# A change to a kernel

A Trainium2 kernel in raw Bass. Each change is traced through the code before it is run; then its result is given, and at the end why.

## The inputs

The reference program's inputs, by name, type and shape:

~~~text
x: float32 [100000, 64]
src: int32 [25000]
dst: int32 [25000]
edge_attr_2: float32 [25000, 2]
edge_weight: float32 [25000]
L0_gnn_W1: float32 [192, 64]
L0_gnn_b1: float32 [64]
L0_gnn_g1: float32 [64]
L0_gnn_be1: float32 [64]
L0_gnn_W2: float32 [64, 64]
L0_gnn_b2: float32 [64]
L0_gnn_g2: float32 [64]
L0_gnn_be2: float32 [64]
L0_gnn_W3: float32 [64, 64]
L0_gnn_b3: float32 [64]
L0_gnn_g3: float32 [64]
L0_gnn_be3: float32 [64]
L0_gnn_W4: float32 [64, 64]
L0_gnn_b4: float32 [64]
L0_gnn_g4: float32 [64]
L0_gnn_be4: float32 [64]
L1_gnn_Wf1: float32 [130, 64]
L1_gnn_bf1: float32 [64]
L1_gnn_Ws1: float32 [130, 64]
L1_gnn_bs1: float32 [64]
L1_gnn_gamma1: float32 [64]
L1_gnn_beta1: float32 [64]
L1_gnn_Wf2: float32 [130, 64]
L1_gnn_bf2: float32 [64]
L1_gnn_Ws2: float32 [130, 64]
L1_gnn_bs2: float32 [64]
L1_gnn_gamma2: float32 [64]
L1_gnn_beta2: float32 [64]
~~~

## The kernel

This version passes the check below. Parts that the changes do not touch are left out, as marked.

~~~python
import concourse.bass as bass
from concourse import mybir
from contextlib import ExitStack
F32 = mybir.dt.float32
BF16 = mybir.dt.bfloat16
I32 = mybir.dt.int32
ALU = mybir.AluOpType
ACT = mybir.ActivationFunctionType
AX = mybir.AxisListType
N, E, D = 100000, 25000, 64
P = 125
NCOL, ECOL = N // P, E // P
GC = 8
W = GC * D
GT = 4
EG = ECOL // GT
Q = 4
BW = Q * W
NBATCH = NCOL // (GC * Q)
STREAM = [(NBATCH + 1) // 2, NBATCH // 2]
TURNS = STREAM[0] + 1
SPARE = 2 * P
ZC = 2 * (TURNS - 1)
ZR = 31 * ZC
NT = 128 * ZR
EPS = 1e-5
LAYERS = 4
STEPS = 2 * LAYERS
BLK = 32
NB = NCOL // BLK
KA, KB = 112, P - 112
MAGIC = float(0x5F3759DF)
def wait(eng, sem, value):
    if isinstance(value, int) and value <= 0:
        return
    eng.wait_ge(sem, value)
def past(n, k):
    return not isinstance(n, int) or n >= k
def exists(j, u):
    return not isinstance(j, int) or 0 <= j < STREAM[u]
def unit(k, j):
    k, j = (k, j) if k >= 0 else (k + STEPS, j - 1)
    return (k % 2, k // 2, j) if exists(j, k % 2) else None
def nth(l, j, q):
    return Q * LAYERS * j + Q * l + q + 1
class Steps:
    def __init__(self, eng, sem):
        self.eng, self.sem, self.base, self.start, self.count, self.per, self.groups = eng, sem, 0, 0, 0, 0, 0
        self.last = None
    def begin(self, n):
        if self.groups == 1:
            self.per = self.count
        self.groups += 1
        written_out = isinstance(n, int) and isinstance(self.last, int)
        self.last = n
        if isinstance(n, int) and n == 0:
            self.start = self.base
        elif written_out:
            self.start = self.start + self.count
        else:
            self.start = n * self.per + self.base
        self.count = 0
    def phase(self):
        self.base = self.start + self.count
        self.start, self.count, self.groups = self.base, 0, 0
    def __call__(self, ins):
        self.count += 1
        ins.then_inc(self.sem, 1)
        self.eng.wait_ge(self.sem, self.start + self.count)
def by_pairs(eng, total, body, ahead=1):
    body(0, 0)
    body(1, 1)
    end = 2 * ((total - ahead) // 2)
    with eng.Fori(1, end // 2) as h:
        body(2 * h, 0)
        body(2 * h + 1, 1)
    for g in range(end, total):
        body(g, g % 2)
def one_behind(eng, total, front, back):
    def body(g, parity):
        front(g, parity)
        if past(g, 1):
            back(g - 1, 1 - parity)
    by_pairs(eng, total, body)
    back(total - 1, (total - 1) % 2)
def gnn_kernel(nc, x, src, dst, attr, ew, mlp, conv, out, y_tab, x1_tab, agg_tab):
    ctx = ExitStack()
    with ctx:
        def sb(name, shape, dt=F32):
            return ctx.enter_context(nc.sbuf_tensor(name, shape, dt))
        def sem(name):
            return ctx.enter_context(nc.semaphore(name))
        def nodes(t):
            return t[0:N, :].rearrange("(p c) d -> p (c d)", p=P)
        x_v, out_v, y_v, x1_v = nodes(x), nodes(out), nodes(y_tab), nodes(x1_tab)
        agg_v = [nodes(a) for a in agg_tab]
        ident = sb("ident", [128, 128])
        ones = sb("ones", [128, 128])
        ones3 = sb("ones3", [3, 128], BF16)
# ... lines 100 to 112 left out
        b_part = sb("b_part", [3, 3, LAYERS, D], BF16)
        b_rest = sb("b_rest", [3, 2, LAYERS, D])
        b_sel = sb("b_sel", [3, 3, LAYERS, D])
        b_row = sb("b_row", [3, LAYERS, GC, D], BF16)
# ... lines 117 to 142 left out
        vals = v_buf[0:P, 0, :].rearrange("p (b k e d) -> p b k e d", b=2, k=GT, e=2)
        act_e = v_buf[0:P, 1, :].rearrange("p (a k d) -> p a k d", a=4, k=GT)
        area = sb("area", [128, EG * W])
        views = {}
        at = [0]
        def carve(name, n, width):
            views[name] = [area[:, at[0] + k * width:at[0] + (k + 1) * width] for k in range(n)]
            at[0] += n * width
        for name in ("x_even", "y_in", "z_sq", "z_nrm", "h_t", "x_out"):
            carve(name, 2, BW)
        at_m = at[0]
        at[0] = 0
        for name in ("l_x1", "l_a1", "l_a2", "l_xc", "l_sq", "l_a", "l_out"):
            carve(name, 2 if name in ("l_x1", "l_a1", "l_a2", "l_out") else 1, BLK * D)
        assert max(at[0], at_m) <= EG * W
        x_even, y_in, z_sq, z_nrm, h_t, x_out = (
            views[k] for k in ("x_even", "y_in", "z_sq", "z_nrm", "h_t", "x_out"))
        l_x1, l_a1, l_a2, l_xc, l_sq, l_a, l_out = (
            views[k] for k in ("l_x1", "l_a1", "l_a2", "l_xc", "l_sq", "l_a", "l_out"))
        h_keep = area
        blk_s = sb("blk", [128, 2, BLK * D])
        blk = [blk_s[:, k, :] for k in range(2)]
        x_in = [[x_even[u][0:P], e_buf[0:P, 2 * u:2 * u + 2, :].rearrange("p a w -> p (a w)")]
                for u in range(2)]
        x_sq = v_buf[0:P, :, :].rearrange("p a w -> p (a w)")
        x_nrm = [blk[u][0:P] for u in range(2)]
        m_stat = sb("m_stat", [P, 2, 5, 2 * Q * GC])
        OF_LAYER, OF_X = slice(0, Q * GC), slice(Q * GC, 2 * Q * GC)
        zt = sb("zt", [128, W])
        at_t = sb("at_t", [3 * GT, 2, P])
        dve_e = sb("dve_e", [P, 3, GT, D])
        bn_w = sb("bn_w", [P, 10, D])
        f_stat = sb("f_stat", [P, 5, BLK])
        msg = sb("msg", [P, 2, GT, D])
        bn_x = sb("bn_x", [128, 8, 128])
        bn_s = sb("bn_s", [P, 2, 2, D])
        psum = [ctx.enter_context(nc.psum_tensor(f"bank{k}", [128, 512], F32)) for k in range(8)]
        names = """act_step pool_passed w_zero edges_ready w_ready consts iota_done loads_edges loads_w w_copied setup_done zero_tile y_clear agg_clear dve_step
            idx_ready key_ready a_rows0 a_rows1 a_xc a_sq a_hw a_r a_same a_t a_ts a_v a_vals a_sidx a_scattered
            m_x00 m_x01 m_x10 m_x11 m_y0 m_y1 m_mean0 m_mean1 m_xcen0 m_xcen1 m_xsq0 m_xsq1 m_xss0 m_xss1
            m_xrstd0 m_xrstd1 m_xnrm0 m_xnrm1 m_xt0 m_xt1 m_hin0 m_hin1 m_z0 m_z1 m_zsq0 m_zsq1 m_zss0 m_zss1
            m_rstd0 m_rstd1 m_zn0 m_zn1 m_zt0 m_zt1 m_h0 m_h1 m_back0 m_back1 m_out0 m_out1 m_stored0
            m_stored1 pool_step
            c_idx c_slots c_rows0 c_rows1 c_xc c_sq c_hw c_keep c_r c_same c_ht c_zt c_att c_atc c_z c_act c_msg
            c_v c_vals c_sidx c_scattered dve_back d_in0 d_in1 d_used d_gram bn_ready bn_sum bn_done
            f_in0 f_in1 f_mean f_xc f_sq f_a f_out f_stored0 f_stored1""".split()
        S = {name: sem(name) for name in names}
        block = ctx.enter_context(nc.Block())
        def halves(eng, dst_ap, src_ap, done):
            eng.dma_start(dst_ap[0:KA], src_ap[0:KA]).then_inc(done, 16)
            eng.dma_start(dst_ap[KA:P], src_ap[KA:P]).then_inc(done, 16)
        def b8(ap):
            return ap.unsqueeze(2).to_broadcast([ap.shape[0], ap.shape[1], D])
        def cols(ap):
            return ap.rearrange("p (c d) -> p c d", d=D)
        N_ZERO = 16 * ZC
        SETUP_POOL = 5
        N_LOADS_W = 1 + LAYERS * 7 + 2 * (2 * (1 + 2 * GT) + 2)
        D_PER = (32 * (NB - NB // 2), 32 * (NB // 2))
        @block.sync
        def _(sp):
            for e, v in ((0, dst), (1, src)):
                halves(sp, end_i[0:P, e, :], v.rearrange("(p t) -> p t", p=P), S["loads_edges"])
            halves(sp, ew_s[0:P, :], ew.rearrange("(p t) -> p t", p=P), S["loads_edges"])
            halves(sp, at_s[0:P, :, :], attr.rearrange("(p t) k -> p t k", p=P), S["loads_edges"])
            def clear(tab, k, done):
                v = tab.rearrange("(p c) d -> p (c d)", p=128)
                w = ZR // ZC * D
                sp.dma_start(v[:, bass.ds(k * w, w)], zeros[:, :]).then_inc(done, 16)
            sp.wait_ge(S["zero_tile"], 1)
            for k in range(ZC):
                clear(y_tab, k, S["y_clear"])
            sp.wait_ge(S["a_scattered"], 32 * ECOL)
            def batch_cols(j, u):
                return bass.ds((2 * j + u) * BW, BW)
            def load_batch(j, u, jp):
                if past(j, 2):
                    sp.wait_ge(S[f"m_out{u}"], Q * (j - 1))
                halves(sp, x_in[u][jp], x_v[:, batch_cols(j, u)], S[f"m_x{u}{jp}"])
                if past(j, 1):
                    sp.wait_ge(S[f"m_z{u}"], nth(0, j - 1, Q - 1))
                halves(sp, y_in[u], y_v[:, batch_cols(j, u)], S[f"m_y{u}"])
            for u in range(2):
                load_batch(0, u, 0)
            def mlp_turn(j, jp):
                for u in range(2):
                    if exists(j - 1, u):
                        sp.wait_ge(S[f"m_out{u}"], Q * j)
                        halves(sp, x1_v[:, batch_cols(j - 1, u)], x_out[u], S[f"m_stored{u}"])
                    if exists(j + 1, u):
                        load_batch(j + 1, u, 1 - jp)
                if not isinstance(j, int) or j < TURNS - 1:
                    for tab in agg_tab:
                        for k in range(2):
                            clear(tab, 2 * j + k, S["agg_clear"])
            by_pairs(sp, TURNS, mlp_turn, ahead=3)
            for i in range(2):
                sp.wait_ge(S["c_scattered"], 16 * ECOL * (i + 1))
                def agg_block(m, b, i=i):
                    n = i * NB + m
                    if i or not isinstance(m, int) or m >= 2:
                        wait(sp, S["d_used"], n - 1)
                    halves(sp, blk[b], agg_v[i][:, bass.ds(m * BLK * D, BLK * D)], S[f"d_in{b}"])
                by_pairs(sp, NB, agg_block)
            def last_load(m, b):
                if not isinstance(m, int) or m >= 2:
                    sp.wait_ge(S["f_out"], m - 1)
                at_c = m * BLK * D
                halves(sp, l_x1[b], x1_v[:, bass.ds(at_c, BLK * D)], S[f"f_in{b}"])
                halves(sp, l_a1[b], agg_v[0][:, bass.ds(at_c, BLK * D)], S[f"f_in{b}"])
                halves(sp, l_a2[b], agg_v[1][:, bass.ds(at_c, BLK * D)], S[f"f_in{b}"])
            sp.wait_ge(S["bn_done"], 2)
            last_load(0, 0)
            def last_block(m, b):
                if not isinstance(m, int) or m + 1 < NB:
                    last_load(m + 1, 1 - b)
                sp.wait_ge(S["f_out"], m + 1)
                halves(sp, out_v[:, bass.ds(m * BLK * D, BLK * D)], l_out[b], S[f"f_stored{b}"])
            by_pairs(sp, NB, last_block)
            for u in range(2):
                sp.wait_ge(S[f"m_stored{u}"], 32 * STREAM[u])
            sp.wait_ge(S["f_stored0"], 32 * (NB - NB // 2))
            sp.wait_ge(S["f_stored1"], 32 * (NB // 2))
        @block.gpsimd
        def _(pool):
            g = nc.gpsimd
            g.memset(ident[:, :], 0.0).then_inc(S["consts"], 1)
            g.memset(ones[:, :], 1.0).then_inc(S["consts"], 1)
            g.memset(below[:, :, :], 1.0).then_inc(S["consts"], 1)
            g.memset(ones3[:, :], 1.0).then_inc(S["consts"], 1)
            g.memset(e_at[:, :, :, :], 1.0).then_inc(S["consts"], 1)
            pool.wait_ge(S["consts"], SETUP_POOL)
            g.affine_select(out=ident[:, :], in_=ident[:, :], compare_op=ALU.not_equal, fill=1.0, base=0,
                            pattern=[[-1, 128]], channel_multiplier=1).then_inc(S["iota_done"], 1)
            g.affine_select(out=below[:, 1, :], in_=below[:, 1, :], compare_op=ALU.is_gt, fill=0.0, base=0,
# ... lines 278 to 280 left out
            def waits(*pairs):
                for sem_, x in pairs:
                    wait(pool, sem_, x)
                pool.sem_inc(S["pool_passed"], 1)
            def gather(tab, b, e, k, done):
                g.indirect_dma_start(
                    out=rows[:, b, k, e, :], out_offset=None, in_=tab[0:N, :],
                    in_offset=bass.IndirectOffsetOnAxis(ap=g_idx[:, b, e, k:k + 1], axis=0),
                    compute_op=ALU.bypass).then_inc(done, 16)
            def scatter(tab, b, e, k, done):
                g.indirect_dma_start(
                    out=tab[:, :], out_offset=bass.IndirectOffsetOnAxis(ap=s_idx[:, b, e, k:k + 1], axis=0),
                    in_=vals[:, b, k, e, :], in_offset=None, compute_op=ALU.add).then_inc(done, 16)
            def a_gathers(n, b, k):
                for e in range(2):
                    gather(x, b, e, k, S[f"a_rows{b}"])
            for n in range(2):
                pool.wait_ge(S["idx_ready"], n + 1)
                for k in range(GT):
                    a_gathers(n, n, k)
            pool.wait_ge(S["y_clear"], N_ZERO)
            def a_scatters(n, b, k):
                waits((S["a_sidx"], n + 1), (S["a_vals"], GT * n + k + 1),
                      (S["a_scattered"], 32 * (GT * n + k)))
                for e in range(2):
                    scatter(y_tab, b, e, k, S["a_scattered"])
            def a_group(n, b):
                more = not isinstance(n, int) or n + 2 < EG
                if more:
                    waits((S["idx_ready"], n + 3), (S["a_xc"], n + 1))
                for k in range(GT):
                    if more:
                        a_gathers(n + 2, b, k)
                    if past(n, 1):
                        a_scatters(n - 1, 1 - b, k)
# ... lines 316 to 321 left out
                def scaled(o, i_, m, c):
                    return g.tensor_scalar(out=o, in0=i_, scalar1=m, scalar2=c, op0=ALU.mult, op1=ALU.add)
                def times(o, x_, y_):
                    return g.tensor_tensor(out=o, in0=x_, in1=y_, op=ALU.mult)
                def held(ins):
                    step(ins)
                    pool.sem_inc(S["pool_passed"], 1)
# ... lines 329 to 340 left out
            def center(u, j, par):
                pool.wait_ge(S[f"m_mean{u}"], j + 1)
                wait(pool, S[f"m_xt{u}"], Q * j)
                for q in range(Q):
                    c = slice(q * W, (q + 1) * W)
                    g.tensor_tensor(out=cols(x_nrm[u][:, c]), in0=cols(x_in[u][par][:, c]),
                                    in1=b8(m_stat[:, u, 0, q * GC:(q + 1) * GC]), op=ALU.subtract)\
                        .then_inc(S[f"m_xcen{u}"], 1)
            def x_scale(u):
                for q in range(Q):
                    c = slice(q * W, (q + 1) * W)
                    g.tensor_tensor(out=cols(x_nrm[u][:, c]), in0=cols(x_nrm[u][:, c]),
                                    in1=b8(m_stat[:, u, 4, (Q + q) * GC:(Q + q + 1) * GC]), op=ALU.mult)\
                        .then_inc(S[f"m_xnrm{u}"], 1)
# ... lines 355 to 357 left out
            for u in range(2):
                pool.wait_ge(S[f"m_xss{u}"], 1)
                inv_std(m_stat[:, u, 1:5, OF_X], S[f"m_xrstd{u}"])
                pool.wait_ge(S[f"m_xrstd{u}"], 1)
                x_scale(u)
            step.phase()
            def m_turn(j, jp):
                step.begin(j)
                for k in range(STEPS):
                    if unit(k, j):
                        u, l, _ = unit(k, j)
                        more = exists(j + 1, u)
                        if l == LAYERS - 1 and more:
                            waits((S[f"m_zss{u}"], nth(l, j, Q - 1)), (S[f"m_xss{u}"], j + 2))
                            inv_std(m_stat[:, u, 1:5, :], S[f"m_rstd{u}"])
                            pool.wait_ge(S[f"m_rstd{u}"], LAYERS * (j + 1))
                            x_scale(u)
                        else:
# ... lines 376 to 381 left out
            for u in range(2):
                pool.wait_ge(S[f"m_stored{u}"], 32 * STREAM[u])
            for i in range(2):
                tab = x1_tab if i == 0 else agg_tab[0]
                def c_gathers(n, b, k, tab=tab):
                    for e in range(2):
                        gather(tab, b, e, k, S[f"c_rows{b}"])
                base = i * EG
                if i:
                    pool.wait_ge(S["c_xc"], base)
                    pool.wait_ge(S["c_scattered"], 16 * ECOL)
                for n in range(2):
                    pool.wait_ge(S["c_idx"], base + n + 1)
                    for k in range(GT):
                        c_gathers(n, n, k)
                pool.wait_ge(S["agg_clear"], N_ZERO * 2)
                def c_group(n, b, i=i, base=base, c_gathers=c_gathers):
                    more = not isinstance(n, int) or n + 2 < EG
                    if more:
                        waits((S["c_idx"], base + n + 3), (S["c_xc"], base + n + 1))
                    for k in range(GT):
                        if more:
                            c_gathers(n + 2, b, k)
                        if past(n, 1):
                            c_scatter(n - 1, 1 - b, k)
                def c_scatter(n, b, k, i=i, base=base):
                    if k == 0:
                        waits((S["c_sidx"], base + n + 1), (S["c_vals"], base + n + 1))
                    waits((S["c_scattered"], 16 * (GT * (base + n) + k)),)
                    scatter(agg_tab[i], b, 0, k, S["c_scattered"])
                by_pairs(pool, EG, c_group)
                for k in range(GT):
                    c_scatter(EG - 1, (EG - 1) % 2, k)
            def f_block(m, b):
                pool.wait_ge(S["f_mean"], m + 1)
                wait(pool, S["f_a"], m)
                g.tensor_tensor(out=cols(l_xc[0][0:P]), in0=cols(l_x1[b][0:P]), in1=b8(f_stat[:, 0, :]),
                                op=ALU.subtract).then_inc(S["f_xc"], 1)
            by_pairs(pool, NB, f_block)
        def newton(step, var, y, t):
            v = nc.vector
            step(v.tensor_scalar(out=y.bitcast(I32), in0=var.bitcast(I32), scalar1=-0.5, scalar2=MAGIC,
                                 op0=ALU.mult, op1=ALU.add))
            for _ in range(3):
                step(v.scalar_tensor_tensor(out=t, in0=y, scalar=-0.5, in1=y, op0=ALU.mult, op1=ALU.mult))
                step(v.tensor_tensor(out=t, in0=t, in1=var, op=ALU.mult))
                step(v.scalar_tensor_tensor(out=y, in0=t, scalar=1.5, in1=y, op0=ALU.add, op1=ALU.mult))
        def pair(rows_b):
            return rows_b.rearrange("p k e d -> p (k e) d")
        @block.vector
        def _(dve):
# ... lines 433 to 466 left out
            def a_group(n, b):
# ... lines 468 to 473 left out
                v.tensor_tensor(out=cols(xc[:, b]), in0=pair(rows[:, b]), in1=b8(st[:, 1, :]),
                                op=ALU.subtract).then_inc(S["a_xc"], 1)
                for k in range(GT):
                    t = GT * n + k
# ... lines 478 to 517 left out
            def x_mean(u, j, par):
                dve.wait_ge(S[f"m_x{u}{par}"], (j - par) * 16 + 32)
                step(v.tensor_reduce(out=m_stat[:, u, 0, OF_LAYER], in_=cols(x_in[u][par]), axis=AX.X, op=ALU.add))
                v.tensor_scalar(out=m_stat[:, u, 0, OF_LAYER], in0=m_stat[:, u, 0, OF_LAYER], scalar1=1.0 / D, scalar2=None,
                                op0=ALU.mult).then_inc(S[f"m_mean{u}"], 1)
            def x_squares(u, j):
                dve.wait_ge(S[f"m_xsq{u}"], Q * (j + 1))
                v.tensor_reduce(out=m_stat[:, u, 1, OF_X], in_=cols(x_sq), axis=AX.X, op=ALU.add)\
                    .then_inc(S[f"m_xss{u}"], 1)
# ... lines 527 to 532 left out
            def reduce_sq(u, l, j, q):
                dve.wait_ge(S[f"m_zsq{u}"], nth(l, j, q))
                v.tensor_reduce(out=m_stat[:, u, 1, q * GC:(q + 1) * GC], in_=cols(z_sq[u][0:P, q * W:(q + 1) * W]),
                                axis=AX.X, op=ALU.add).then_inc(S[f"m_zss{u}"], 1)
            def scale(u, l, j, q):
                dve.wait_ge(S[f"m_rstd{u}"], LAYERS * j + l + 1)
                wait(dve, S[f"m_zt{u}"], nth(l, j, q) - Q)
                v.tensor_tensor(out=cols(z_nrm[u][0:P, q * W:(q + 1) * W]), in0=cols(psum[4 * u + q][0:P, :]),
                                in1=b8(m_stat[:, u, 4, q * GC:(q + 1) * GC]), op=ALU.mult)\
                    .then_inc(S[f"m_zn{u}"], 1)
# ... lines 543 to 566 left out
            for i in range(2):
# ... lines 568 to 570 left out
                def c_front(n, b, i=i, base=base):
# ... lines 572 to 575 left out
                    if i == 0:
# ... lines 577 to 579 left out
                        v.tensor_tensor(out=cols(xc[:, b]), in0=pair(rows[:, b]), in1=b8(st[:, 1, :]),
                                        op=ALU.subtract).then_inc(S["c_xc"], 1)
                    else:
                        v.tensor_tensor(out=cols(xc[:, b]), in0=pair(rows[:, b]),
# ... lines 584 to 627 left out
                step.begin(0)
                dve.wait_ge(S["d_used"], NB * (i + 1))
                v.tensor_tensor(out=bn_x[:, 0], in0=psum[0][:, 0:128], in1=ident[:, :], op=ALU.mult)\
                    .then_inc(S["bn_ready"], 1)
# ... lines 632 to 636 left out
                step(v.tensor_tensor(out=bn_w[:, 4:6, :], in0=sums[:, :, 0, :], in1=sums[:, :, 1, :], op=ALU.add))
                step(v.tensor_scalar(out=bn_w[:, 4:6, :], in0=bn_w[:, 4:6, :], scalar1=1.0 / N, scalar2=None,
                                     op0=ALU.mult))
                step(v.tensor_tensor(out=bn_w[:, 6, :], in0=bn_w[:, 5, :], in1=bn_w[:, 5, :], op=ALU.mult))
                step(v.tensor_tensor(out=bn_w[:, 7, :], in0=bn_w[:, 4, :], in1=bn_w[:, 6, :], op=ALU.subtract))
                step(v.tensor_scalar(out=bn_w[:, 7, :], in0=bn_w[:, 7, :], scalar1=0.0, scalar2=EPS,
                                     op0=ALU.max, op1=ALU.add))
                newton(step, bn_w[:, 7, :], bn_w[:, 8, :], bn_w[:, 9, :])
                step(v.tensor_tensor(out=bn_s[:, i, 0, :], in0=bn_w[:, 8, :], in1=bn_gb[:, i, 0, :], op=ALU.mult))
                step(v.tensor_tensor(out=bn_w[:, 9, :], in0=bn_w[:, 5, :], in1=bn_s[:, i, 0, :], op=ALU.mult))
                v.tensor_tensor(out=bn_s[:, i, 1, :], in0=bn_gb[:, i, 1, :], in1=bn_w[:, 9, :],
                                op=ALU.subtract).then_inc(S["bn_done"], 1)
                dve.wait_ge(S["bn_done"], i + 1)
                step.phase()
            def spread(i, k):
                return bn_s[:, i, k, :].unsqueeze(1).to_broadcast([P, BLK, D])
            def f_block(m, b):
                step.begin(m)
                dve.wait_ge(S[f"f_in{b}"], (m - b) * 48 + 96)
                wait(dve, S["f_xc"], m)
                step(v.tensor_reduce(out=f_stat[:, 0, :], in_=cols(l_x1[b][0:P]), axis=AX.X, op=ALU.add))
                v.tensor_scalar(out=f_stat[:, 0, :], in0=f_stat[:, 0, :], scalar1=1.0 / D, scalar2=None,
                                op0=ALU.mult).then_inc(S["f_mean"], 1)
                agg1, agg2, a = cols(l_a1[b][0:P]), cols(l_a2[b][0:P]), cols(l_a[0][0:P])
                step(v.tensor_tensor(out=a, in0=agg1, in1=spread(0, 0), op=ALU.mult))
                step(v.tensor_tensor(out=a, in0=a, in1=spread(0, 1), op=ALU.add))
                step(v.tensor_tensor(out=agg2, in0=agg2, in1=spread(1, 0), op=ALU.mult))
                step(v.tensor_tensor(out=agg2, in0=agg2, in1=spread(1, 1), op=ALU.add))
                dve.wait_ge(S["f_sq"], m + 1)
                step(v.tensor_reduce(out=f_stat[:, 1, :], in_=cols(l_sq[0][0:P]), axis=AX.X, op=ALU.add))
                step(v.tensor_scalar(out=f_stat[:, 2, :], in0=f_stat[:, 1, :], scalar1=1.0 / D, scalar2=EPS,
                                     op0=ALU.mult, op1=ALU.add))
                newton(step, f_stat[:, 2, :], f_stat[:, 3, :], f_stat[:, 4, :])
                v.scalar_tensor_tensor(out=agg1, in0=cols(l_xc[0][0:P]), scalar=0.0, in1=b8(f_stat[:, 3, :]),
                                       op0=ALU.max, op1=ALU.mult).then_inc(S["f_a"], 1)
                dve.wait_ge(S["f_a"], m + 1)
                step(v.tensor_tensor(out=a, in0=a, in1=agg1, op=ALU.add))
                step(v.scalar_tensor_tensor(out=agg2, in0=a, scalar=0.0, in1=agg2, op0=ALU.max, op1=ALU.add))
                wait(dve, S[f"f_stored{b}"], (m - b) * 16)
                v.scalar_tensor_tensor(out=cols(l_out[b][0:P]), in0=agg2, scalar=0.0, in1=cols(l_x1[b][0:P]),
                                       op0=ALU.max, op1=ALU.add).then_inc(S["f_out"], 1)
            by_pairs(dve, NB, f_block)
        @block.scalar
        def _(act):
            a = nc.scalar
            step = Steps(act, S["act_step"])
            def load(dst_ap, src_ap):
                act.dma_start(dst_ap, src_ap).then_inc(S["loads_w"], 16)
                n_loads[0] += 1
            n_loads = [0]
            load(w_raw[:, 0, :], mlp["W1"][0:128, :])
            for l in range(LAYERS):
                w = mlp["W1"][128:192, :] if l == 0 else mlp[f"W{l + 1}"]
                for h in range(2):
                    load(w_raw[h * D:(h + 1) * D, 1 + l, :], w)
                    load(gain[h * D:(h + 1) * D, l:l + 1], mlp[f"g{l + 1}"].unsqueeze(1))
                    load(shift[h * D:(h + 1) * D, l:l + 1], mlp[f"be{l + 1}"].unsqueeze(1))
                load(b_raw[:, l, :], mlp[f"b{l + 1}"].unsqueeze(0).to_broadcast([3, D]))
            act.wait_ge(S["w_zero"], 2)
            for i in range(2):
# ... lines 697 to 706 left out
            act.wait_ge(S["edges_ready"], 1)
            def copy(o, i_):
                return a.activation(o, i_, ACT.Copy)
            def group_of(table, n):
                return table[:, :, bass.ds(GT * n, GT)]
            for n in range(2):
                copy(g_idx[:, n], group_of(end_i, n)).then_inc(S["idx_ready"], 1)
            copy(e_key[:, 0], group_of(end_f, 0)).then_inc(S["key_ready"], 1)
            act.wait_ge(S["a_rows0"], 128)
            copy(g_idx[:, 0], group_of(end_i, 2)).then_inc(S["idx_ready"], 1)
            def a_group(n, b):
                act.wait_ge(S["a_xc"], n + 1)
                a.activation(sq[:, b], xc[:, b], ACT.Square).then_inc(S["a_sq"], 1)
                for k in range(GT):
                    t = GT * n + k
                    act.wait_ge(S["a_t"], t + 1)
                    wait(act, S["a_v"], t - 1)
                    copy(s_t[:, k % 2, :], psum[2 + k % 2][:, 0:2 * P]).then_inc(S["a_ts"], 1)
                    act.wait_ge(S["a_v"], t + 1)
                    wait(act, S["a_scattered"], 32 * (t + 1 - 2 * GT))
                    copy(vals[:, b, k].rearrange("p e d -> p (e d)"), psum[4 + k % 2][0:P, 0:2 * D])\
                        .then_inc(S["a_vals"], 1)
                    if k == 0 and (not isinstance(n, int) or n + 1 < EG):
                        wait(act, S["a_sidx"], n)
                        copy(e_key[:, 1 - b], group_of(end_f, n + 1)).then_inc(S["key_ready"], 1)
                    if k == 2 and (not isinstance(n, int) or n + 3 < EG):
                        act.wait_ge(S[f"a_rows{1 - b}"], (n + b) * 64 + 128)
                        copy(g_idx[:, 1 - b], group_of(end_i, n + 3)).then_inc(S["idx_ready"], 1)
            by_pairs(act, EG, a_group, ahead=3)
            def x_squares(u, j, q):
                act.wait_ge(S[f"m_xcen{u}"], Q * j + q + 1)
                wait(act, S["m_xss0"], j + u)
                wait(act, S["m_xss1"], j)
                c = slice(q * W, (q + 1) * W)
                a.activation(x_sq[:, c], x_nrm[u][:, c], ACT.Square).then_inc(S[f"m_xsq{u}"], 1)
            for u in range(2):
                for q in range(Q):
# ... lines 744 to 768 left out
            for i in range(2):
# ... lines 770 to 773 left out
                for n in range(2):
                    copy(g_idx[:, n], group_of(end_i, n)).then_inc(S["c_idx"], 1)
                def c_slots(n, b, base=base):
                    c = n + base
                    wait(act, S["c_same"], GT * (c - 1))
                    copy(e_key[:, b], group_of(end_f, n)).then_inc(S["c_slots"], 1)
                    wait(act, S["c_att"], c - 1)
                    copy(e_at[:, b, :, 0:2], at_s[:, bass.ds(GT * n, GT), :]).then_inc(S["c_slots"], 1)
                c_slots(0, 0)
                act.wait_ge(S["c_rows0"], i * EG * 64 + 128)
                copy(g_idx[:, 0], group_of(end_i, 2)).then_inc(S["c_idx"], 1)
                def c_body(n, b, i=i, base=base, c_slots=c_slots):
                    c = n + base
                    if i == 0:
                        act.wait_ge(S["c_xc"], c + 1)
                        a.activation(sq[:, b], xc[:, b], ACT.Square).then_inc(S["c_sq"], 1)
                    act.wait_ge(S["c_att"], c + 1)
                    copy(at_t[:, b, :], psum[3][0:3 * GT, 0:P]).then_inc(S["c_atc"], 1)
                    if not isinstance(n, int) or n + 1 < EG:
                        c_slots(n + 1, 1 - b)
# ... lines 794 to 796 left out
                    wait(act, S["c_z"], c)
                    a.activation(zt[:, 0:Q * P], psum[2][:, 0:Q * P], ACT.Relu).then_inc(S["c_zt"], 1)
                    if i == 0:
                        act.wait_ge(S["c_hw"], c + 1)
                        copy(h_keep[0:P, bass.ds(n * W, W)], hw[:, b].rearrange("p k e d -> p (k e d)"))\
                            .then_inc(S["c_keep"], 1)
                    if not isinstance(n, int) or n + 3 < EG:
                        act.wait_ge(S[f"c_rows{1 - b}"], i * EG * 64 + (n + b) * 64 + 128)
                        copy(g_idx[:, 1 - b], group_of(end_i, n + 3)).then_inc(S["c_idx"], 1)
                    if past(n, 1):
                        c_results(n - 1, 1 - b)
                def c_messages(n, b, base=base):
                    c = n + base
                    step.begin(n)
                    act.wait_ge(S["c_z"], c + 1)
                    wait(act, S["c_msg"], c)
                    z = psum[4 + b][0:P, :].rearrange("p (k w) -> p k w", w=128)
                    step(a.activation(act_e[:, 1], z[:, :, D:], ACT.Abs))
                    step(a.activation(act_e[:, 2], act_e[:, 1], ACT.Exp, scale=-1.0))
                    a.activation(act_e[:, 3], act_e[:, 2], ACT.Ln, bias=ones[0:P, 0:1])
                    a.activation(act_e[:, 0], z[:, :, 0:D], ACT.Exp, scale=-1.0).then_inc(S["c_act"], 1)
                def c_results(n, b, base=base):
                    c = n + base
                    wait(act, S["c_scattered"], 16 * GT * (c - 1))
                    copy(s_idx[:, b, 0], to_i[:, bass.ds(GT * n, GT)]).then_inc(S["c_sidx"], 1)
                    act.wait_ge(S["c_v"], GT * (c + 1))
                    copy(vals[:, b, :, 0, :], psum[6][0:P, 0:GT * D].rearrange("p (k d) -> p k d", d=D))\
                        .then_inc(S["c_vals"], 1)
                by_pairs(act, EG, c_body, ahead=3)
                c_messages(EG - 1, (EG - 1) % 2)
                c_results(EG - 1, (EG - 1) % 2)
                step.phase()
            def f_block(m, b):
                act.wait_ge(S["f_xc"], m + 1)
                wait(act, S["f_a"], m)
                a.activation(l_sq[0][0:P], l_xc[0][0:P], ACT.Square).then_inc(S["f_sq"], 1)
            by_pairs(act, NB, f_block)
        @block.tensor
        def _(pe):
            t_ = nc.tensor
            pe.wait_ge(S["iota_done"], 3)
            pe.wait_ge(S["w_ready"], 1)
            idp = ident[0:P, 0:P]
            def key_row(b, e, k, bank, at_c):
                return t_.matmul(bank[0:P, at_c:at_c + P], e_key[:, b, e, k:k + 1].to_broadcast([P, P]), idp,
                                 start=True, stop=True)
            def a_keys(n, b, tiles):
                for k in tiles:
                    wait(pe, S["a_same"], 2 * (GT * n + k) - 2)
                    for e in range(2):
                        last = key_row(b, e, k, psum[k % 2], e * P)
                    last.then_inc(S["a_r"], 1)
            pe.wait_ge(S["key_ready"], 1)
            a_keys(0, 0, (0, 1))
            def a_group(n, b):
                a_keys(n, b, (2, 3))
                pe.wait_ge(S["a_hw"], n + 1)
                for k in range(GT):
# ... lines 855 to 859 left out
                    t_.matmul(psum[2 + k % 2][D:128, 0:2 * P], hw[:, b, k, 0, :], same[:, k % 2, 1, :],
                              start=True, stop=True).then_inc(S["a_t"], 1)
                    pe.wait_ge(S["a_ts"], t + 1)
                    wait(pe, S["a_vals"], t - 1)
# ... lines 864 to 872 left out
            def four(bank, source, q, n):
                for a in range(Q):
                    if n == P:
                        last = t_.transpose(bank[:, a * P:(a + 1) * P],
                                            source[0:P, q * W + a * 128:q * W + (a + 1) * 128], idp)
                    else:
                        last = t_.transpose(bank[0:P, a * 128:(a + 1) * 128],
                                            source[:, q * W + a * P:q * W + (a + 1) * P], ident[:, :])
                return last
            def m_turn(j, jp):
                for k in range(STEPS):
# ... lines 884 to 889 left out
                    if exists(j, u):
                        if l == 0:
                            for q in range(Q):
                                pe.wait_ge(S[f"m_xnrm{u}"], Q * j + q + 1)
                                wait(pe, S[f"m_out{u}"], Q * (j - 1) + q + 1 if past(j, 1) else 0)
                                four(bank[q], x_nrm[u], q, P).then_inc(S[f"m_xt{u}"], 1)
                            pe.wait_ge(S[f"m_y{u}"], 32 * (j + 1))
# ... lines 897 to 918 left out
            for i in range(2):
# ... lines 920 to 925 left out
                def c_keys(n, b, tiles, base=base):
                    for k in tiles:
                        wait(pe, S["c_same"], GT * (n + base) + k - 1)
                        key_row(b, 0, k, psum[k % 2], 0).then_inc(S["c_r"], 1)
# ... lines 930 to 954 left out
                def c_back(n, b, base=base):
# ... lines 956 to 963 left out
                    for k in range(GT):
                        pe.wait_ge(S["c_same"], GT * c + k + 1)
                        t_.matmul(psum[6][0:P, k * D:(k + 1) * D], same[:, k // 2, k % 2, b * P:(b + 1) * P], msg[:, b, k, :],
                                  start=True, stop=True).then_inc(S["c_v"], 1)
                one_behind(pe, EG, c_front, c_back)
                pe.wait_ge(S["c_same"], GT * EG * (i + 1))
                def d_block(m, b, i=i):
                    pe.wait_ge(S[f"d_in{b}"], i * D_PER[b] + (m - b) * 16 + 32)
                    for j in range(BLK // 2):
                        pair_ = blk[b][0:P, j * 128:(j + 1) * 128]
                        last = t_.matmul(psum[0][:, 0:128], pair_, pair_, start=not past(m, 1) and j == 0,
                                         stop=isinstance(m, int) and m == NB - 1 and j == BLK // 2 - 1)
                    last.then_inc(S["d_used"], 1)
                by_pairs(pe, NB, d_block)
                pe.wait_ge(S["bn_ready"], 2 * (i + 1))
                for h in range(2):
                    last = t_.matmul(psum[1][0:P, h * 128:(h + 1) * 128], ones[:, 0:P], bn_x[:, h], start=True,
                                     stop=True)
                last.then_inc(S["bn_sum"], 1)
_MLP = [f"{n}{l}" for l in range(1, 5) for n in ("W", "b", "g", "be")]
_CONV = ["Wf", "bf", "Ws", "bs", "gamma", "beta"]
def kernel(**inputs):
    import numpy as np
    import concourse.bacc as bacc
    from concourse.bass_utils import run_bass_kernel_spmd
    nc = bacc.Bacc("TRN2", target_bir_lowering=False, num_devices=1)
    arrays, aps = {}, {}
    for name, value in inputs.items():
        a = np.ascontiguousarray(value)
        arrays[f"in_{name}"] = a
        aps[name] = nc.dram_tensor(f"in_{name}", a.shape, mybir.dt.from_np(a.dtype), kind="ExternalInput").ap()
    out = nc.dram_tensor("out", (N, D), F32, kind="ExternalOutput").ap()
    tables = [nc.dram_tensor(name, (NT, D), F32).ap() for name in ("y_tab", "x1_tab", "agg1_tab", "agg2_tab")]
    gnn_kernel(nc, aps["x"], aps["src"], aps["dst"], aps["edge_attr_2"], aps["edge_weight"],
               {k: aps[f"L0_gnn_{k}"] for k in _MLP},
               [{k: aps[f"L1_gnn_{k}{i}"] for k in _CONV} for i in (1, 2)],
               out, tables[0], tables[1], tables[2:])
    r = run_bass_kernel_spmd(nc, [arrays], core_ids=[0])
    return r.results[0]["out"]
~~~

## The check

Each version is built for the chip and then run in the instruction-level simulator with its race detector on. The run must end, and the outputs must be finite and agree with the reference within bounds. A version can fail by a data race, a semaphore race, a deadlock, NaN or inf, wrong values, a read of memory that it has not written, or a refusal by the build. The simulator fills memory that was never written with NaN and refuses most reads of bytes that still belong to an earlier tile.

## Change 1, to the kernel above

~~~diff
--- before.py
+++ after.py
@@ -152,13 +152,13 @@
             carve(name, 2, BW)
         at_m = at[0]
         at[0] = 0
-        for name in ("l_x1", "l_a1", "l_a2", "l_xc", "l_sq", "l_a", "l_out"):
-            carve(name, 2 if name in ("l_x1", "l_a1", "l_a2", "l_out") else 1, BLK * D)
+        for name in ("l_x1", "l_keep", "l_a1", "l_a2", "l_xc", "l_sq"):
+            carve(name, 1 if name == "l_sq" else 2, BLK * D)
         assert max(at[0], at_m) <= EG * W
         x_even, y_in, z_sq, z_nrm, h_t, x_out = (
             views[k] for k in ("x_even", "y_in", "z_sq", "z_nrm", "h_t", "x_out"))
-        l_x1, l_a1, l_a2, l_xc, l_sq, l_a, l_out = (
-            views[k] for k in ("l_x1", "l_a1", "l_a2", "l_xc", "l_sq", "l_a", "l_out"))
+        l_x1, l_keep, l_a1, l_a2, l_xc, l_sq = (
+            views[k] for k in ("l_x1", "l_keep", "l_a1", "l_a2", "l_xc", "l_sq"))
         h_keep = area
         blk_s = sb("blk", [128, 2, BLK * D])
         blk = [blk_s[:, k, :] for k in range(2)]
@@ -172,9 +172,10 @@
         at_t = sb("at_t", [3 * GT, 2, P])
         dve_e = sb("dve_e", [P, 3, GT, D])
         bn_w = sb("bn_w", [P, 10, D])
-        f_stat = sb("f_stat", [P, 5, BLK])
+        f_stat = sb("f_stat", [P, 6, BLK])
+        t_part, t_rest, t_sel, t_row = b_part[:, :, 0:2], b_rest[:, :, 0:2], b_sel[:, :, 0:2], b_row[:, 0:2]
         msg = sb("msg", [P, 2, GT, D])
-        bn_x = sb("bn_x", [128, 8, 128])
+        bn_x = sb("bn_x", [128, 2, 128])
         bn_s = sb("bn_s", [P, 2, 2, D])
         psum = [ctx.enter_context(nc.psum_tensor(f"bank{k}", [128, 512], F32)) for k in range(8)]
         names = """act_step pool_passed w_zero edges_ready w_ready consts iota_done loads_edges loads_w w_copied setup_done zero_tile y_clear agg_clear dve_step
@@ -185,7 +186,8 @@
             m_stored1 pool_step
             c_idx c_slots c_rows0 c_rows1 c_xc c_sq c_hw c_keep c_r c_same c_ht c_zt c_att c_atc c_z c_act c_msg
             c_v c_vals c_sidx c_scattered dve_back d_in0 d_in1 d_used d_gram bn_ready bn_sum bn_done
-            f_in0 f_in1 f_mean f_xc f_sq f_a f_out f_stored0 f_stored1""".split()
+            f_x0 f_x1 f_agg0 f_agg1 f_mean f_xc f_sq f_ss f_keep f_p f_h f_sum f_h2 f_added f_out f_rows f_stored0
+            f_stored1""".split()
         S = {name: sem(name) for name in names}
         block = ctx.enter_context(nc.Block())
         def halves(eng, dst_ap, src_ap, done):
@@ -244,21 +246,34 @@
                         wait(sp, S["d_used"], n - 1)
                     halves(sp, blk[b], agg_v[i][:, bass.ds(m * BLK * D, BLK * D)], S[f"d_in{b}"])
                 by_pairs(sp, NB, agg_block)
-            def last_load(m, b):
-                if not isinstance(m, int) or m >= 2:
-                    sp.wait_ge(S["f_out"], m - 1)
-                at_c = m * BLK * D
-                halves(sp, l_x1[b], x1_v[:, bass.ds(at_c, BLK * D)], S[f"f_in{b}"])
-                halves(sp, l_a1[b], agg_v[0][:, bass.ds(at_c, BLK * D)], S[f"f_in{b}"])
-                halves(sp, l_a2[b], agg_v[1][:, bass.ds(at_c, BLK * D)], S[f"f_in{b}"])
+            def block_cols(m):
+                return bass.ds(m * BLK * D, BLK * D)
+            def load_x(m, b):
+                if past(m, 2):
+                    sp.wait_ge(S["f_xc"], m - 1)
+                    sp.wait_ge(S["f_keep"], m - 1)
+                halves(sp, l_x1[b], x1_v[:, block_cols(m)], S[f"f_x{b}"])
+            def load_agg(m, b):
+                if past(m, 2):
+                    sp.wait_ge(S["f_sum"], Q * (m - 1))
+                halves(sp, l_a1[b], agg_v[0][:, block_cols(m)], S[f"f_agg{b}"])
+                halves(sp, l_a2[b], agg_v[1][:, block_cols(m)], S[f"f_agg{b}"])
+            def store_block(m, b):
+                sp.wait_ge(S["f_out"], m + 1)
+                halves(sp, out_v[:, block_cols(m)], blk[b], S[f"f_stored{b}"])
             sp.wait_ge(S["bn_done"], 2)
-            last_load(0, 0)
+            load_x(0, 0)
+            load_agg(0, 0)
+            load_x(1, 1)
             def last_block(m, b):
                 if not isinstance(m, int) or m + 1 < NB:
-                    last_load(m + 1, 1 - b)
-                sp.wait_ge(S["f_out"], m + 1)
-                halves(sp, out_v[:, bass.ds(m * BLK * D, BLK * D)], l_out[b], S[f"f_stored{b}"])
-            by_pairs(sp, NB, last_block)
+                    load_agg(m + 1, 1 - b)
+                if not isinstance(m, int) or m + 2 < NB:
+                    load_x(m + 2, b)
+                if past(m, 1):
+                    store_block(m - 1, 1 - b)
+            by_pairs(sp, NB, last_block, ahead=2)
+            store_block(NB - 1, (NB - 1) % 2)
             for u in range(2):
                 sp.wait_ge(S[f"m_stored{u}"], 32 * STREAM[u])
             sp.wait_ge(S["f_stored0"], 32 * (NB - NB // 2))
@@ -412,11 +427,21 @@
                 by_pairs(pool, EG, c_group)
                 for k in range(GT):
                     c_scatter(EG - 1, (EG - 1) % 2, k)
+            def f_center(m, b):
+                pool.wait_ge(S["f_mean"], m + 1)
+                if past(m, 2):
+                    pool.wait_ge(S["f_sum"], Q * (m - 1))
+                g.tensor_tensor(out=cols(l_xc[b][0:P]), in0=cols(l_x1[b][0:P]), in1=b8(f_stat[:, b, :]),
+                                op=ALU.subtract).then_inc(S["f_xc"], 1)
+            f_center(0, 0)
             def f_block(m, b):
-                pool.wait_ge(S["f_mean"], m + 1)
-                wait(pool, S["f_a"], m)
-                g.tensor_tensor(out=cols(l_xc[0][0:P]), in0=cols(l_x1[b][0:P]), in1=b8(f_stat[:, 0, :]),
-                                op=ALU.subtract).then_inc(S["f_xc"], 1)
+                for i, part in enumerate((l_a1, l_a2)):
+                    pool.wait_ge(S[f"f_agg{b}"], (m - b) * 32 + 64)
+                    g.tensor_tensor(out=cols(part[b][0:P]), in0=cols(part[b][0:P]),
+                                    in1=bn_s[:, i, 0, :].unsqueeze(1).to_broadcast([P, BLK, D]),
+                                    op=ALU.mult).then_inc(S["f_p"], 1)
+                    if i == 0 and (not isinstance(m, int) or m + 1 < NB):
+                        f_center(m + 1, 1 - b)
             by_pairs(pool, NB, f_block)
         def newton(step, var, y, t):
             v = nc.vector
@@ -648,34 +673,58 @@
                                 op=ALU.subtract).then_inc(S["bn_done"], 1)
                 dve.wait_ge(S["bn_done"], i + 1)
                 step.phase()
-            def spread(i, k):
-                return bn_s[:, i, k, :].unsqueeze(1).to_broadcast([P, BLK, D])
+            offs = bn_s[0:3, :, 1, :]
+            step(v.tensor_copy(t_part[:, 0], offs))
+            step(v.tensor_tensor(out=t_rest[:, 0], in0=offs, in1=t_part[:, 0], op=ALU.subtract))
+            step(v.tensor_copy(t_part[:, 1], t_rest[:, 0]))
+            step(v.tensor_tensor(out=t_rest[:, 1], in0=t_rest[:, 0], in1=t_part[:, 1], op=ALU.subtract))
+            step(v.tensor_copy(t_part[:, 2], t_rest[:, 1]))
+            step(v.tensor_scalar(out=t_sel[:, 0], in0=t_part[:, 0], scalar1=ident[0:3, 0:1], scalar2=None,
+                                 op0=ALU.mult))
+            for k in (1, 2):
+                step(v.scalar_tensor_tensor(out=t_sel[:, k], in0=t_part[:, k], scalar=ident[0:3, k:k + 1],
+                                            in1=t_sel[:, k - 1], op0=ALU.mult, op1=ALU.add))
+            for i in range(2):
+                v.tensor_copy(t_row[:, i], t_sel[:, 2, i].unsqueeze(1).to_broadcast([3, GC, D]))\
+                    .then_inc(S["f_rows"], 1)
+            def f_mean(m, b):
+                dve.wait_ge(S[f"f_x{b}"], (m - b) * 16 + 32)
+                if past(m, 2):
+                    dve.wait_ge(S["f_xc"], m - 1)
+                step(v.tensor_reduce(out=f_stat[:, b, :], in_=cols(l_x1[b][0:P]), axis=AX.X, op=ALU.add))
+                v.tensor_scalar(out=f_stat[:, b, :], in0=f_stat[:, b, :], scalar1=1.0 / D,
+                                scalar2=None, op0=ALU.mult).then_inc(S["f_mean"], 1)
+            def f_result(m, b):
+                for q in range(Q):
+                    c = slice(q * W, (q + 1) * W)
+                    dve.wait_ge(S["f_h2"], Q * m + q + 1)
+                    if past(m, 2):
+                        dve.wait_ge(S[f"f_stored{b}"], (m - b) * 16)
+                    v.tensor_tensor(out=blk[b][0:P, c], in0=x_sq[:, c], in1=psum[4 + q][0:P, :], op=ALU.add)\
+                        .then_inc(S["f_added"], 1)
+                dve.wait_ge(S["f_added"], Q * (m + 1))
+                dve.wait_ge(S["f_keep"], m + 1)
+                v.scalar_tensor_tensor(out=blk[b][0:P], in0=blk[b][0:P], scalar=0.0, in1=l_keep[b][0:P],
+                                       op0=ALU.max, op1=ALU.add).then_inc(S["f_out"], 1)
+            f_mean(0, 0)
+            step.phase()
             def f_block(m, b):
                 step.begin(m)
-                dve.wait_ge(S[f"f_in{b}"], (m - b) * 48 + 96)
-                wait(dve, S["f_xc"], m)
-                step(v.tensor_reduce(out=f_stat[:, 0, :], in_=cols(l_x1[b][0:P]), axis=AX.X, op=ALU.add))
-                v.tensor_scalar(out=f_stat[:, 0, :], in0=f_stat[:, 0, :], scalar1=1.0 / D, scalar2=None,
-                                op0=ALU.mult).then_inc(S["f_mean"], 1)
-                agg1, agg2, a = cols(l_a1[b][0:P]), cols(l_a2[b][0:P]), cols(l_a[0][0:P])
-                step(v.tensor_tensor(out=a, in0=agg1, in1=spread(0, 0), op=ALU.mult))
-                step(v.tensor_tensor(out=a, in0=a, in1=spread(0, 1), op=ALU.add))
-                step(v.tensor_tensor(out=agg2, in0=agg2, in1=spread(1, 0), op=ALU.mult))
-                step(v.tensor_tensor(out=agg2, in0=agg2, in1=spread(1, 1), op=ALU.add))
+                if not isinstance(m, int) or m + 1 < NB:
+                    f_mean(m + 1, 1 - b)
                 dve.wait_ge(S["f_sq"], m + 1)
-                step(v.tensor_reduce(out=f_stat[:, 1, :], in_=cols(l_sq[0][0:P]), axis=AX.X, op=ALU.add))
-                step(v.tensor_scalar(out=f_stat[:, 2, :], in0=f_stat[:, 1, :], scalar1=1.0 / D, scalar2=EPS,
+                v.tensor_reduce(out=f_stat[:, 2, :], in_=cols(l_sq[0][0:P]), axis=AX.X, op=ALU.add)\
+                    .then_inc(S["f_ss"], 1)
+                dve.wait_ge(S["f_ss"], m + 1)
+                step(v.tensor_scalar(out=f_stat[:, 3, :], in0=f_stat[:, 2, :], scalar1=1.0 / D, scalar2=EPS,
                                      op0=ALU.mult, op1=ALU.add))
-                newton(step, f_stat[:, 2, :], f_stat[:, 3, :], f_stat[:, 4, :])
-                v.scalar_tensor_tensor(out=agg1, in0=cols(l_xc[0][0:P]), scalar=0.0, in1=b8(f_stat[:, 3, :]),
-                                       op0=ALU.max, op1=ALU.mult).then_inc(S["f_a"], 1)
-                dve.wait_ge(S["f_a"], m + 1)
-                step(v.tensor_tensor(out=a, in0=a, in1=agg1, op=ALU.add))
-                step(v.scalar_tensor_tensor(out=agg2, in0=a, scalar=0.0, in1=agg2, op0=ALU.max, op1=ALU.add))
-                wait(dve, S[f"f_stored{b}"], (m - b) * 16)
-                v.scalar_tensor_tensor(out=cols(l_out[b][0:P]), in0=agg2, scalar=0.0, in1=cols(l_x1[b][0:P]),
-                                       op0=ALU.max, op1=ALU.add).then_inc(S["f_out"], 1)
+                newton(step, f_stat[:, 3, :], f_stat[:, 4, :], f_stat[:, 5, :])
+                v.scalar_tensor_tensor(out=cols(l_xc[b][0:P]), in0=cols(l_xc[b][0:P]), scalar=0.0,
+                                       in1=b8(f_stat[:, 4, :]), op0=ALU.max, op1=ALU.mult).then_inc(S["f_h"], 1)
+                if past(m, 1):
+                    f_result(m - 1, 1 - b)
             by_pairs(dve, NB, f_block)
+            f_result(NB - 1, (NB - 1) % 2)
         @block.scalar
         def _(act):
             a = nc.scalar
@@ -826,11 +875,27 @@
                 c_messages(EG - 1, (EG - 1) % 2)
                 c_results(EG - 1, (EG - 1) % 2)
                 step.phase()
+            def f_ahead(m, b):
+                act.wait_ge(S["f_xc"], m + 1)
+                wait(act, S["f_ss"], m)
+                a.activation(l_sq[0][0:P], l_xc[b][0:P], ACT.Square).then_inc(S["f_sq"], 1)
+                if past(m, 2):
+                    act.wait_ge(S["f_out"], m - 1)
+                copy(l_keep[b][0:P], l_x1[b][0:P]).then_inc(S["f_keep"], 1)
+            f_ahead(0, 0)
+            def f_second(m):
+                for q in range(Q):
+                    act.wait_ge(S["f_sum"], Q * m + q + 1)
+                    if past(m, 1):
+                        act.wait_ge(S["f_added"], Q * (m - 1) + q + 1)
+                    a.activation(x_sq[:, q * W:(q + 1) * W], psum[q][0:P, :], ACT.Relu).then_inc(S["f_h2"], 1)
             def f_block(m, b):
-                act.wait_ge(S["f_xc"], m + 1)
-                wait(act, S["f_a"], m)
-                a.activation(l_sq[0][0:P], l_xc[0][0:P], ACT.Square).then_inc(S["f_sq"], 1)
+                if not isinstance(m, int) or m + 1 < NB:
+                    f_ahead(m + 1, 1 - b)
+                if past(m, 1):
+                    f_second(m - 1)
             by_pairs(act, NB, f_block)
+            f_second(NB - 1)
         @block.tensor
         def _(pe):
             t_ = nc.tensor
@@ -980,6 +1045,23 @@
                     last = t_.matmul(psum[1][0:P, h * 128:(h + 1) * 128], ones[:, 0:P], bn_x[:, h], start=True,
                                      stop=True)
                 last.then_inc(S["bn_sum"], 1)
+            pe.wait_ge(S["f_rows"], 2)
+            def f_block(m, b):
+                for q in range(Q):
+                    c = slice(q * W, (q + 1) * W)
+                    if past(m, 1):
+                        pe.wait_ge(S["f_added"], Q * (m - 1) + q + 1)
+                    pe.wait_ge(S["f_p"], 2 * m + 1)
+                    for i in range(2):
+                        t_.matmul(psum[4 * i + q][0:P, :], ones3[:, 0:P], t_row[:, i].rearrange("p c d -> p (c d)"),
+                                  start=True, stop=False)
+                    t_.matmul(psum[q][0:P, :], idp, l_a1[b][0:P, c], start=False, stop=False)
+                    pe.wait_ge(S["f_h"], m + 1)
+                    t_.matmul(psum[q][0:P, :], idp, l_xc[b][0:P, c], start=False, stop=True)
+                    pe.wait_ge(S["f_p"], 2 * m + 2)
+                    t_.matmul(psum[4 + q][0:P, :], idp, l_a2[b][0:P, c], start=False, stop=True)\
+                        .then_inc(S["f_sum"], 1)
+            by_pairs(pe, NB, f_block)
 _MLP = [f"{n}{l}" for l in range(1, 5) for n in ("W", "b", "g", "be")]
 _CONV = ["Wf", "bf", "Ws", "bs", "gamma", "beta"]
 def kernel(**inputs):
~~~

### Trace

1. Hunks in order.
- Carve list: `l_a`, `l_out` go; `l_keep` comes; `l_xc` becomes double; `l_sq` stays single.
- `f_stat` has 6 rows; `t_part`, `t_rest`, `t_sel`, `t_row` are views of the `b_*` tiles; `bn_x` shrinks to 2 planes.
- Semaphores: `f_in*` and `f_a` go; `f_x*`, `f_agg*`, `f_ss`, `f_keep`, `f_p`, `f_h`, `f_sum`, `f_h2`, `f_added`, `f_rows` come.
- SP: separate `load_x`, `load_agg`, `store_block`; stores come from `blk`.
- Pool: `f_center` one block ahead, and the scaling of `l_a1`, `l_a2`.
- DVE: offset rows split into bf16 parts, `f_mean`, `f_result`, a reordered `f_block`.
- ACT: `f_ahead`, `f_second`. PE: a new `f_block` over banks 0 to 7.

2. Space and trips. The carve is five names twice plus `l_sq` once, 11 * 2048 = 22528 words, against EG * W = 50 * 512 = 25600. It was 4 * 2 + 3 = 11 before, so it fits. NB = 800 / 32 = 25. With `ahead=1`, trips 0 and 1 are written out, 2 to 23 loop, 24 is written out. SP with `ahead=2` has end = 22, so 22, 23 and 24 are integers. There m = 22 loads x block 24, m = 23 loads agg block 24, and no load passes block 24.

3. Does `bn_x` with 2 planes suffice? PE reads `bn_x[:, h]` for h in 0, 1, and DVE writes `bn_x[:, 0]`. The DVE lines that fill the rest are left out, so only the printed uses can be confirmed.

4. Are the offset rows legal and written? `offs` is [3, 2, 64], as are `t_part[:, 0]` and `t_rest[:, 0]`. `t_sel[:, 0]` takes part 0 on row 0 through the identity column, and k = 1, 2 add parts 1 and 2 on their rows. Each is under `step`. `t_row[:, i]` is [3, 8, 64], flattened to 512 bf16 columns, and `ones3` is bf16 too. PE waits for `f_rows` 2. The bytes are written under these names before the read.

5. Are DMA counts right? `load_x` adds 32 per block, and DVE waits (m - b) * 16 + 32: m = 0 gives 32, m = 2 gives 64, m = 24 gives 416, which is 13 loads. `load_agg` adds 64, and Pool waits (m - b) * 32 + 64: m = 2 gives 128. These are full counts, as the Trainium skill's DMA page demands before data is taken as landed. The next load of a parity is issued only after a consumer of the former one has finished: `f_xc` m - 1 for x (which implies `f_mean` and so the full count), `f_sum` Q * (m - 1) for agg. Two loads are not mixed on a parity's semaphore.

6. Are the PE groups sound? For each q, bank q and bank 4 + q start with a `start=True` bias matmul over 125 x 512, so the whole used bank is opened. `l_a1` and `l_xc` add in bank q, `l_a2` in bank 4 + q. Block 0 reaches all eight banks only after `f_rows`, hence after `bn_done` 2, when DVE has read bank 1. For block 1, `f_added` q + 1 guards both banks, since the DVE add follows the ACT read through `f_h2`. ACT reads bank q only after `f_sum` Q * m + q + 1, when PE has moved to other banks.

7. Do the DVE step counts hold? `f_mean(0, 0)` takes one step, then `phase` closes it. Block 0 takes 1 + 1 + 10 = 12 steps, block 1 takes 12, so `per` = 12 is recorded when group 1 begins, and block 24 starts at 24 * 12 + base. The count agrees with the waits.

8. Start of the pipeline, by hand. DVE posts `f_mean` 1. Pool `f_center(0)` posts `f_xc` 1. ACT `f_ahead(0)` squares (`f_sq` 1) and copies (`f_keep` 1). Pool scales `l_a1` of block 0 (`f_p` 1). DVE `f_block(0)` posts `f_mean` 2 from x block 1, then `f_ss` 1 and `f_h` 1. Pool centers block 1 (`f_xc` 2) and scales `l_a2` (`f_p` 2). PE runs block 0 and posts `f_sum` 1 to 4. ACT `f_block(0)` calls `f_ahead(1, 1)`: `f_xc` 2 and `f_ss` 1 are met, giving `f_sq` 2 and `f_keep` 2. `past(0, 1)` is false, so no `f_second` has run yet.

9. ACT trip 1: does it reach `f_second(0)`? The code is `f_ahead(m + 1, 1 - b)` first, then `f_second(m - 1)`. So `f_ahead(2, 0)` comes first. It waits for `f_xc` 3: SP loads x block 2 after `f_xc` 1 and `f_keep` 1, DVE `f_block(1)` calls `f_mean(2, 0)` whose wait is `f_xc` 1, and Pool's `f_center(2, 0)` waits for `f_mean` 3 and `f_sum` 4, which PE has posted. It waits for `f_ss` 2, which DVE `f_block(1)` posts from `f_sq` 2. Both are met, and the Square is issued.

10. Next in `f_ahead(2, 0)`: `if past(m, 2): act.wait_ge(S["f_out"], m - 1)`, that is `f_out` >= 1. The only increment of `f_out` is the last instruction of DVE's `f_result`. Its first call is `f_result(0, 0)`, at the end of DVE `f_block(1)`. That begins with `dve.wait_ge(S["f_h2"], 1)`. The only increments of `f_h2` are the Relu instructions in ACT's `f_second`. The first, `f_second(0)`, stands behind `f_ahead(2, 0)` in ACT's own stream. ACT waits for `f_out` 1, DVE waits for `f_h2` 1, and `f_h2` 1 lies behind ACT's wait. The cycle is closed.

11. Could another path break it? `f_second(0)` is called nowhere earlier: `f_ahead(0, 0)` is the only call before the loop, and trip 0 skips `f_second`. `wait_ge` holds the stream of its engine, and `f_out` starts at 0. The indices are plain integers here, so register handling is not involved. The remaining engines stall too: SP's `store_block(0)` waits for `f_out` 1, and PE block 1 waits for `f_added` 1, which DVE posts only after `f_h2` 1.

12. Could a race come before it? `x_sq` and `blk` writes in this phase stand behind the stall. `l_x1[0]` is reloaded behind `f_xc` 1 and `f_keep` 1. `l_xc[0]` is rewritten by `f_center(2)` behind `f_sum` 4, after ACT's square (through `f_ss`, `f_h`) and PE's reads. `l_sq` is rewritten behind `f_ss`. `f_stat[:, 0, :]` is rewritten behind `f_xc` 1. Pool's `l_a1[1]` scaling follows its full load count. Nothing unordered appears on the way.

13. Weighing. The cycle of step 10 is met on every schedule, in the second ACT trip of the final phase, after everything earlier has run. The one unseen place is the fill of `bn_x`, which could at most be a build refusal and has no printed sign. The forecast is a hang: ACT on `f_out` >= 1, DVE on `f_h2` >= 1.

Verdict before the run: it deadlocks (chance of passing: 2 in 100).

### Result

The version deadlocked.

~~~text
DeadlockException: Deadlock detected!
simulate(): machine quiescent with 14 timeline(s) still parked — deadlock:
  Core 0: DVE waits for ACT, ACT waits for DVE.
  The program has branches, so an instruction said to be still to come may never run.
  Core 0: DVE is stuck at I-6975 (TensorTensor, kernel.py:703): f_h2 (Sem214) is 0 and must be >= 1. ACT I-9719 (Activation, kernel.py:891) would add 1, but comes 1 instruction after I-9717, where ACT is stuck; 19 more instructions would add to it.
  Core 0: ACT is stuck at I-9717 (Activation, kernel.p
~~~

## Trying a fix

Step 10 found it: DVE parked on `f_h2` >= 1 (0, kernel.py:703); ACT parked at I-9717, one instruction before I-9719, which would raise it. The ACT line is cut. The repair must issue `f_second(m - 1)` before `f_ahead(m + 1, 1 - b)`.

~~~diff
--- before.py
+++ after.py
@@ -891,8 +891,8 @@
                     a.activation(x_sq[:, q * W:(q + 1) * W], psum[q][0:P, :], ACT.Relu).then_inc(S["f_h2"], 1)
             def f_block(m, b):
+                if past(m, 1):
+                    f_second(m - 1)
                 if not isinstance(m, int) or m + 1 < NB:
                     f_ahead(m + 1, 1 - b)
-                if past(m, 1):
-                    f_second(m - 1)
             by_pairs(act, NB, f_block)
             f_second(NB - 1)
~~~

In trip m, `f_second(m - 1)` needs `f_sum` of block m - 1, whose `f_h` rests on the Square issued in trip m - 2. DVE can then post `f_out` m, for which `f_ahead(m + 1)` waits. Counts and buffers are unchanged, and `f_added` still guards `x_sq`. The risk is a race or wrong value in code the hang kept from running, such as the bias matmuls; the printed waits appear to cover these. Chance of passing: 86 in 100.

The patched version passed the check.

The pass confirms that the ordering removes the hang; it was not run on a chip. The patch cures the fault. It keeps the `f_out` guard on `l_keep` and gives up only the Square's place ahead of four Relus. "must issue" is too strong: in a repair by reordering, only the `l_keep` copy and its `f_out` wait had to move. The bias matmuls were not all code "the hang kept from running": block 0's ran.

## Why change 1 failed

The deciding rule comes from the code: a wait cannot precede, in one stream, the instruction its producer needs. The Trainium skill's PSUM page says ScalarE's queue is strict FIFO. Before the change, ACT's `f_block` waited only for `f_xc` and for `f_a` of the previous block, whose Square ACT had already issued. A chip would hang too (not run).

The trace in hindsight. Step 10 decided it, with step 11 ruling out an earlier `f_second(0)`; the real cause was reached, and the patched version's pass bears it out. Recounts agree: 11 * 2048 = 22528, 12 DVE steps per block up to block 23 (block 24, without `f_mean`, takes 11), 416 = 13 * 32, and `f_ss` 2 and `f_xc` 3 met before the stall. Steps 3 and 13 rest on left-out lines: "could at most be a build refusal" about the `bn_x` fill is a guess, since the printed lines exclude no other outcome. Step 13's "one unseen place" is false too: the earlier uses of the `b_*` tiles, which the `t_*` views overwrite, are also left out. The pass shows the smaller `bn_x` to be enough for this check.

To carry over. When a pipelined block bundles "next block" work ahead of "previous block" work on one engine, check each wait in the bundle from the first trip where it becomes active: its producer must not need, directly or through other engines, the work placed behind it in the same stream.
